# A change to a kernel

A Trainium2 kernel in raw Bass. Each change is traced through the code before it is run; then its result is given, and at the end why.

## The inputs

The reference program's inputs, by name, type and shape:

~~~text
x: float32 [8, 1024, 128]
adj: int32 [8, 1024, 1024]
L0_gnn_W: float32 [256, 128]
L0_gnn_b: float32 [128]
L1_gnn_Wqkv: float32 [384, 128]
L1_gnn_bqkv: float32 [384]
L1_gnn_Wo: float32 [128, 128]
L1_gnn_bo: float32 [128]
L1_gnn_ln1_g: float32 [128]
L1_gnn_ln1_b: float32 [128]
L1_gnn_W1: float32 [512, 128]
L1_gnn_b1: float32 [512]
L1_gnn_W2: float32 [128, 512]
L1_gnn_b2: float32 [128]
L1_gnn_ln2_g: float32 [128]
L1_gnn_ln2_b: float32 [128]
~~~

## The kernel

This version passes the check below. Parts that the changes do not touch are left out, as marked.

~~~python
import concourse.bass as bass
from concourse import mybir
from contextlib import ExitStack
fp32 = mybir.dt.float32
bf16 = mybir.dt.bfloat16
i32 = mybir.dt.int32
ALU = mybir.AluOpType
ACT = mybir.ActivationFunctionType
AX = mybir.AxisListType
B, N, C = 8, 1024, 128
P = 128
T = N // P
HALF = N // 2
TH = T // 2
S = 25
LW = 32
DEST, COUNT = 25, 26
HEADS, D = 8, 16
DFF = 4 * C
FC = DFF // P
EPS = 1e-5
SCALE = 1.0 / D ** 0.5
MASKED = -float(2 ** 100)
GROUP = 4
SPAN = P // GROUP
PAIRS = 2 * T
UNITS = 4
SAFE = (60.0 / SCALE) ** 2
CHUNKS = 8
CW = N // CHUNKS
FINE_SIZES = [6, 8, 10, 12, 18, 25]
SIZES = [8, 12, 16, 20, 25]
Q_PART = [0, 0, 1, 1, 0, 2]
K_PART = [0, 1, 0, 1, 2, 0]
SPLIT = len(Q_PART) * D
SHIFT = 3
MAGIC = float(0x5F3759DF)
CONTEXT_AFTER = {2: 0, 6: 1}
ROWS_AT = {1: 5, 2: 5, 3: 6}
FULL_AT = 49
RANKS_AT = 53
WARM_STATS, WARM_END = 8, 3
NORM_FROM = 12
BARS_FROM = 56
TURN_AT = 57
MASK_EVERY = 4
class Chain:
    def __init__(self, eng, sem):
        self.eng, self.sem, self.n = eng, sem, 0
    def step(self, ins):
        ins.then_inc(self.sem, 1)
        self.n += 1
    def settle(self):
        self.eng.wait_ge(self.sem, self.n)
    def link(self, ins):
        self.step(ins)
        self.settle()
def program(nc, x, adj, L0_W, L0_b, Wqkv, bqkv, Wo, bo, ln1_g, ln1_b, W1, b1, W2, b2, ln2_g, ln2_b, out):
    h_table = nc.dram_tensor("h_table", [N + 1, C], fp32).ap()
    h_rows = nc.dram_tensor("h_rows", [B, N, C], fp32).ap()
    lists = nc.dram_tensor("neighbour_lists", [N, LW], i32).ap()
    pooled = nc.dram_tensor("pooled_rows", [N, C], fp32).ap()
    parts_d = nc.dram_tensor("qk_parts", [3 * 2 * C, N], bf16).ap()
    ctx = ExitStack()
    with ctx:
        def sb(name, shape, dt=fp32):
            return ctx.enter_context(nc.sbuf_tensor(name, shape, dt))
        sem_ids = []
        def sem(name):
            s = ctx.enter_context(nc.semaphore(name))
            sem_ids.append(s.num)
            return s
        identf = sb("identf", [P, P])
        identb = sb("identb", [P, P], bf16)
        negident = sb("negident", [P, P], bf16)
        before = sb("before", [P, P], bf16)
        onesb = sb("onesb", [P, P], bf16)
        ones_row = sb("ones_row", [1, P])
        head_sum = sb("head_sum", [P, HEADS], bf16)
        prio_i = sb("prio_i", [P, N], i32)
        prio = prio_i[:, :].bitcast(fp32)
        node_i = sb("node_i", [P, T], i32)
        level_i = sb("level_i", [P, COUNT], i32)
        level = sb("level", [P, COUNT])
        w_l0 = sb("w_l0", [P, 2, C])
        wqkvT = sb("wqkvT", [P, 3 * C])
        woT = sb("woT", [P, C])
        w1T = sb("w1T", [P, DFF])
        w2T = sb("w2T", [P, FC, C])
        rows = sb("bias_rows", [P, 8, C])
        L0B, BV, BO, G1, B1R, B2, G2, B2R = range(8)
        bqk = sb("bqk", [P, 2])
        b1c = sb("b1c", [P, FC])
        xh = sb("xh", [P, T, C])
        adj_t = sb("adj_t", [P, 2, N], i32)
        adj_m = sb("adj_m", [P, N], i32)
        vals = sb("vals", [P, T, LW])
        lst = sb("lst", [P, T, LW], i32)
        rank_i = sb("rank_i", [P, T], i32)
        onehot = sb("onehot", [P, T, COUNT], bf16)
        above = sb("above", [P, T, COUNT], bf16)
        abovesum = sb("abovesum", [P, COUNT], bf16)
        rprod = sb("rprod", [P, T, COUNT])
        cnt = sb("cnt", [P, T])
        full = sb("full", [P, 1 + T])
        crowded = sb("crowded", [1 + T, 1])
        crowded_i = sb("crowded_i", [1 + T, 1], i32)
        cand = sb("cand", [P, T, CHUNKS * 8])
        left = sb("left", [P, 2, CHUNKS * 8])
        st1 = sb("st1", [P, T, 6]); mv1 = sb("mv1", [P, T, 2]); nw1 = sb("nw1", [P, 5, T])
        st2 = sb("st2", [P, T, 6]); st3 = sb("st3", [P, T, 6])
        mv23 = sb("mv23", [P, 2 * T, 2]); nw23 = sb("nw23", [P, 5, 2 * T])
        mv2, mv3 = mv23[:, 0:T, :], mv23[:, T:2 * T, :]
        nw2, nw3 = nw23[:, :, 0:T], nw23[:, :, T:2 * T]
        lsorted = sb("lsorted", [P, T, LW], i32)
        nb = sb("nb", [P, 2, S, C])
        agg = sb("agg", [P, 2, C])
        x1 = sb("x1", [P, T, C])
        h2 = sb("h2", [P, T, C])
        x1p = sb("x1p", [P, T, C])
        qs = sb("qs", [P, HEADS, N], bf16)
        ks = sb("ks", [P, HEADS, N], bf16)
        va = sb("va", [P, T, HEADS, SPAN])
        m1 = sb("m1", [P, T, N], bf16)
        barred = sb("barred", [P, T, N], bf16)
        ctx_raw = sb("ctx_raw", [P, HALF])
        shr = ctx_raw[0:HEADS * T, 0:P]
        rden = sb("rden", [P, TH, GROUP])
        ctxn = sb("ctxn", [P, T, C])
        shift = sb("shift", [P, HEADS * T])
        shf = sb("shf", [HEADS * T, P])
        shp = sb("shp", [HEADS * T, 3, P], bf16)
        nrm = sb("nrm", [HEADS, 4])
        nflag = sb("nflag", [1, 2])
        nflag_i = sb("nflag_i", [1, 1], i32)
        region = sb("region", [P, 12288])
        def view(at, shape):
            n = 1
            for k in shape:
                n *= k
            v = region[:, at:at + n]
            if len(shape) == 2:
                v = v.rearrange("p (a b) -> p a b", a=shape[0])
            return v
        turned = view(0, [N])
        y2 = view(0, [T, C])
        y = view(1024, [T, C])
        hid = view(2048, [FC, HALF])
        hl = view(4096, [T, C])
        h2T = view(4096, [N])
        sq = region[:, 4096:5120].bitcast(bf16).rearrange("p (a n) -> p a n", a=2)
        hT = view(5120, [N])
        aT = view(6144, [N])
        resid = view(5120, [2, N])
        ag = view(7168, [T, C])
        qkf = view(7168, [2, N])
        parts = region[:, 9216:12288].bitcast(bf16).rearrange("p (j a n) -> p j a n", j=3, a=2)
        keys = view(0, [T, N])
        probs = region[:, 8192:12288].rearrange("p (j a n) -> p j a n", j=4, a=2)
        wstage = region[:, 8192:10240]
        sc = ctx.enter_context(nc.psum_tensor("sc", [P, 4, HALF], fp32))
        cb = ctx.enter_context(nc.psum_tensor("cb", [P, 2, HALF], fp32))
        ax = ctx.enter_context(nc.psum_tensor("ax", [P, 2, HALF], fp32))
        ax0, ax1 = ax[:, 0, :], ax[:, 1, :]
        s_w_in = sem("w_in")
        s_wT_ready = sem("wT_ready")
        s_setup_dve = sem("setup_dve")
        s_zero_out = sem("zero_out")
        s_dve_chain = sem("dve_chain")
        s_x_in = sem("x_in")
        s_rstd1 = sem("rstd1")
        s_h_ready = sem("h_ready")
        s_h_rows_out = sem("h_rows_out")
        s_h_table_out = sem("h_table_out")
        s_adj_in0 = sem("adj_in0")
        s_adj_in1 = sem("adj_in1")
        s_adj_mask_in = sem("adj_mask_in")
        s_adj_used = sem("adj_used")
        s_m1_ready = sem("m1_ready")
        s_full_ready = sem("full_ready")
        s_full_rows = sem("full_rows")
        s_crowded = sem("crowded")
        s_rank_in = sem("rank_in")
        s_rank_counts = sem("rank_counts")
        s_ranks = sem("ranks")
        s_lists_out = sem("lists_out")
        s_lists_in = sem("lists_in")
        s_pool0 = sem("pool0")
        s_pool1 = sem("pool1")
        s_pool2 = sem("pool2")
        s_pool3 = sem("pool3")
        s_pool4 = sem("pool4")
        s_pool5 = sem("pool5")
        s_pool6 = sem("pool6")
        s_pool7 = sem("pool7")
        s_pooled_ready = sem("pooled_ready")
        s_pooled_out0 = sem("pooled_out0")
        s_pooled_out1 = sem("pooled_out1")
        s_nb_used = sem("nb_used")
        s_hl_in = sem("hl_in")
        s_ag_in = sem("ag_in")
        s_x1_in = sem("x1_in")
        s_hT_ready = sem("hT_ready")
        s_hT_sb = sem("hT_sb")
        s_aT_ready = sem("aT_ready")
        s_aT_sb = sem("aT_sb")
        s_lin_ready = sem("lin_ready")
        s_rstd2 = sem("rstd2")
        s_h2_near = sem("h2_near")
        s_h2_far = sem("h2_far")
        s_h2T_ready = sem("h2T_ready")
        s_h2T_sb = sem("h2T_sb")
        s_q_ready = sem("q_ready")
        s_k_ready = sem("k_ready")
        s_v_ready = sem("v_ready")
        s_qk_f = sem("qk_f")
        s_part_ready = sem("part_ready")
        s_mid_ready = sem("mid_ready")
        s_low_ready = sem("low_ready")
        s_parts_out0 = sem("parts_out0")
        s_parts_out1 = sem("parts_out1")
        s_parts_out2 = sem("parts_out2")
        s_qk_in0 = sem("qk_in0")
# ... lines 224 to 263 left out
        s_out_stored = sem("out_stored")
        sem_range = range(min(sem_ids), max(sem_ids) + 1)
        assert len(sem_range) == len(sem_ids)
        def clear_semaphores():
            nc.gpsimd.dma_reset()
            nc.gpsimd.sem_clear(sem_range)
            nc.all_engine_barrier()
        with nc.Block() as block:
            @block.gpsimd
            def _(pool):
# ... lines 274 to 289 left out
                pool.affine_select(out=head_sum[:, :], in_=head_sum[:, :], compare_op=ALU.is_ge, fill=0.0, base=D - 1,
                                   pattern=[[D, HEADS]], channel_multiplier=-1)
                pool.iota(prio_i[:, :], pattern=[[-1, N]], base=N, channel_multiplier=0)
                pool.iota(node_i[:, :], pattern=[[P, T]], base=0, channel_multiplier=1)
                pool.iota(level_i[:, :], pattern=[[1, COUNT]], base=0, channel_multiplier=0).then_inc(s_setup_dve, 1)
            @block.vector
            def _(dve):
                nc.vector.memset(agg[:, 0, :], 0.0)
                nc.vector.memset(lst[:, :, :], 0)
                dve.wait_ge(s_setup_dve, 3)
                nc.vector.tensor_copy(prio, prio_i[:, :])
                nc.vector.tensor_copy(level[:, :], level_i[:, :])
        clear_semaphores()
        def rows_of(t):
            return t[0:N, :].rearrange("(t p) c -> p t c", p=P)
        def moments(ch, src, st, mv, tiles=(0, T), fill=None):
            for h in range(tiles[0] // TH, tiles[1] // TH):
                if fill is not None:
                    fill(h)
                    ch.settle()
                for t in range(h * TH, (h + 1) * TH):
                    ch.step(nc.vector.bn_stats(st[:, t, :], src[:, t, :]))
            ch.settle()
            for t in range(*tiles):
                ch.step(nc.vector.bn_aggr(mv[:, t, :], st[:, t, :]))
            ch.settle()
        def inverse_roots(ch, mv, w, k, done):
            v = mv[:, k, 1]
            ch.step(nc.vector.tensor_scalar(w[:, 0, k], v, EPS, None, ALU.add))
            ch.link(nc.vector.tensor_scalar(w[:, 1, k], v, EPS, 0.5, ALU.add, ALU.mult))
            ch.link(nc.vector.tensor_scalar(w[:, 3, k].bitcast(i32), w[:, 0, k].bitcast(i32), 1, None,
                                            ALU.logical_shift_right))
            ch.link(nc.vector.tensor_scalar(w[:, 2, k].bitcast(i32), w[:, 3, k].bitcast(i32), -1.0, MAGIC,
                                            ALU.mult, ALU.add))
            for _ in range(3):
                ch.link(nc.vector.tensor_tensor(w[:, 3, k], w[:, 2, k], w[:, 2, k], ALU.mult))
                ch.link(nc.vector.tensor_tensor(w[:, 3, k], w[:, 3, k], w[:, 1, k], ALU.mult))
                ch.link(nc.vector.scalar_tensor_tensor(out=w[:, 2, k], in0=w[:, 3, k], scalar=1.5, in1=w[:, 2, k],
                                                       op0=ALU.subtract, op1=ALU.mult))
            ch.step(nc.vector.tensor_scalar(w[:, 4, k], w[:, 2, k], -1.0, None, ALU.mult))
            nc.vector.tensor_tensor(w[:, 3, k], mv[:, k, 0], w[:, 2, k], ALU.mult).then_inc(done, 1)
        def row_stats(ch, src, st, mv, w, done, tiles=(0, T), fill=None):
            moments(ch, src, st, mv, tiles, fill)
            inverse_roots(ch, mv, w, slice(*tiles), done)
        def slot(s, first, pooling, main, post):
            block_ctx = nc.Block()
            block = block_ctx.__enter__()
            OUT = [s_pooled_out0, s_pooled_out1]
            ADJ = [s_adj_in0, s_adj_in1]
            POOL = [s_pool0, s_pool1, s_pool2, s_pool3, s_pool4, s_pool5, s_pool6, s_pool7]
            PARTS_OUT = [s_parts_out0, s_parts_out1, s_parts_out2]
            sizes = SIZES if main else FINE_SIZES
            pieces = [(0, T)] if main else [(0, TH), (TH, T)]
            zbank, hbank = (cb, cb) if main else (sc[:, 0:2, :], sc[:, 2:4, :])
            def hid_bank(i):
                return sc[:, i - 2, :] if main and i in (2, 3) else hbank[:, i % 2, :]
            QK_IN = [s_qk_in0, s_qk_in1]
            QK_LOADS = 2 * len(Q_PART) * 16
            prepare = pooling and not main
            zero_row = first and not pooling
            W_LOADS = 16 * (1 + 3 + 1 + FC + 1 + 8 + 2 + FC)
            @block.sync
            def _(sp):
# ... lines 353 to 367 left out
                def graph(t, b):
                    return t[bass.ds(b, 1), :, :].rearrange("a (t p) c -> p (a t) c", p=P)
# ... lines 370 to 376 left out
                def load_adj(t):
                    if t >= 2:
                        sp.wait_ge(s_adj_used, t - 1)
                    sp.dma_start(adj_t[:, t % 2, :], adj[bass.ds(s + 2, 1), t * P:(t + 1) * P, :].rearrange("a p n -> p (a n)")).then_inc(ADJ[t % 2], 16)
                def load_xh():
                    sp.dma_start(xh[:, :, :], graph(x, s + 2)).then_inc(s_x_in, 16)
                if first and main:
                    load_xh()
# ... lines 385 to 393 left out
                if main:
# ... lines 395 to 411 left out
                    with sp.If(wide > 0):
                        sp.wait_ge(s_gshift_parts, 1)
                        for j in range(3):
                            sp.dma_start(qs[SPLIT + j:SPLIT + j + 1, :, :].rearrange("p h (t n) -> p (h t) n", t=T), shp[:, j, :]).then_inc(s_shift_in, 16)
                if post:
                    for n, (lo, hi) in enumerate(pieces):
                        sp.wait_ge(s_out_ready, n + 1)
                        sp.dma_start(out[bass.ds(s - 1, 1), lo * P:hi * P, :].rearrange("a (t p) c -> p (a t) c", p=P), y2[:, lo:hi, :]).then_inc(s_out_stored, 16)
                if first:
                    for t in range(2, T):
                        load_adj(t)
                    sp.wait_ge(s_h_ready, T)
                    sp.dma_start(graph(h_rows, s + 2), xh[:, :, :]).then_inc(s_h_rows_out, 16)
                    if pooling:
                        sp.wait_ge(s_pooled_ready, T)
                    sp.dma_start(rows_of(h_table), xh[:, :, :]).then_inc(s_h_table_out, 16)
                    sp.wait_ge(s_h_rows_out, 16)
                    sp.wait_ge(s_h_table_out, 16)
                if zero_row:
                    sp.wait_ge(s_zero_out, 16)
                if prepare:
                    sp.wait_ge(s_w_in, W_LOADS)
                if post:
                    sp.wait_ge(s_out_stored, 16 * len(pieces))
            @block.gpsimd
            def _(pool):
                def keep():
                    if post:
                        pool.wait_ge(s_out_ready, 1)
                    pool.wait_ge(s_h2_near, TH)
                    nc.gpsimd.tensor_copy(x1p[:, :, :], x1[:, :, :]).then_inc(s_kept, 1)
# ... lines 443 to 446 left out
                    def send(t):
                        pool.wait_ge(s_pooled_ready, t + 1)
                        pool.indirect_dma_start(out=pooled[:, :], out_offset=bass.IndirectOffsetOnAxis(ap=lsorted[:, t, DEST:DEST + 1], axis=0),
                                                in_=agg[:, t % 2, :], in_offset=None).then_inc(OUT[t % 2], 16)
# ... lines 451 to 454 left out
                        def gather(lo, hi):
                            for k in range(lo, hi):
                                pool.indirect_dma_start(out=nb[:, t % 2, k, :], out_offset=None, in_=h_table[:, :],
                                                        in_offset=bass.IndirectOffsetOnAxis(ap=lsorted[:, t, k:k + 1], axis=0)).then_inc(POOL[t], 16)
# ... lines 459 to 480 left out
            def _(dve):
                ch = Chain(dve, s_dve_chain)
                def add_halves(dst, src, j, ready, used, tiles=(0, T)):
                    for h in range(tiles[0] // TH, tiles[1] // TH):
                        dve.wait_ge(ready, h + 1)
                        ch.step(nc.vector.tensor_tensor(dst[:, h * TH:(h + 1) * TH, :], src[:, h, :].rearrange("p (t c) -> p t c", t=TH),
                                                        rows[:, j:j + 1, :].to_broadcast([P, TH, C]), ALU.add))
                    ch.settle()
                    dve.sem_inc(used, 1)
                def row(j, tiles):
                    return rows[:, j:j + 1, :].to_broadcast([P, tiles[1] - tiles[0], C])
                def scaled(v, g, tiles):
                    for t in range(*tiles):
                        ch.step(nc.vector.tensor_scalar(v[:, t, :], v[:, t, :], nw3[:, 4, t:t + 1], nw3[:, 3, t:t + 1], ALU.mult, ALU.add))
                    ch.settle()
                    k = slice(*tiles)
                    ch.link(nc.vector.tensor_tensor(v[:, k, :], v[:, k, :], row(g, tiles), ALU.mult))
                def residual(n):
                    tiles = pieces[n]
                    def fill(h):
                        dve.wait_ge(s_proj_ready, h + 1)
                        ch.step(nc.vector.scalar_tensor_tensor(out=y[:, h * TH:(h + 1) * TH, :], in0=h2[:, h * TH:(h + 1) * TH, :], scalar=0.0,
                                                               in1=cb[:, h, :].rearrange("p (t c) -> p t c", t=TH), op0=ALU.max, op1=ALU.add))
                    if main:
                        moments(ch, y, st3, mv3, tiles, fill)
                        dve.sem_inc(s_y_filled, 1)
                    else:
                        row_stats(ch, y, st3, mv3, nw3, s_rstd3, tiles, fill)
                        dve.wait_ge(s_rstd3, n + 1)
                def z_rows(n):
                    tiles = pieces[n]
                    k = slice(*tiles)
                    scaled(y, G1, tiles)
                    nc.vector.tensor_tensor(y[:, k, :], y[:, k, :], row(B1R, tiles), ALU.add).then_inc(s_z_ready, 1)
                    dve.wait_ge(s_z_ready, n + 1)
                def finish(n):
                    tiles = pieces[n]
                    k = slice(*tiles)
                    add_halves(y2, ax, B2, s_ffn_ready, s_ffn_used, tiles)
                    ch.link(nc.vector.tensor_tensor(y2[:, k, :], y2[:, k, :], y[:, k, :], ALU.add))
                    row_stats(ch, y2, st3, mv3, nw3, s_rstd4, tiles)
                    dve.wait_ge(s_rstd4, n + 1)
                    scaled(y2, G2, tiles)
                    ch.link(nc.vector.tensor_tensor(y2[:, k, :], y2[:, k, :], row(B2R, tiles), ALU.add))
                    nc.vector.tensor_tensor(y2[:, k, :], y2[:, k, :], x1p[:, k, :], ALU.add).then_inc(s_out_ready, 1)
                def linear():
                    dve.wait_ge(s_x1_in, 16)
                    def fill(h):
                        dve.wait_ge(s_lin_ready, h + 1)
                        v = x1[:, h * TH:(h + 1) * TH, :]
                        ch.step(nc.vector.scalar_tensor_tensor(out=v, in0=sc[:, h, :].rearrange("p (t c) -> p t c", t=TH), scalar=0.0, in1=v,
                                                               op0=ALU.max, op1=ALU.add))
                    moments(ch, x1, st2, mv2, fill=fill)
                def next_h2():
                    dve.wait_ge(s_rstd2, 1)
                    for t in range(TH, T):
                        nc.vector.tensor_scalar(h2[:, t, :], x1[:, t, :], nw2[:, 4, t:t + 1], nw2[:, 3, t:t + 1], ALU.mult, ALU.add).then_inc(s_h2_far, 1)
                def qk_parts():
                    for a in range(2):
                        dve.wait_ge(s_qk_f, 2 * a + 2)
                        nc.vector.tensor_copy(parts[:, 0, a, :], qkf[:, a, :]).then_inc(s_part_ready, 1)
                        dve.wait_ge(s_part_ready, a + 1)
                        ch.link(nc.vector.tensor_tensor(resid[:, a, :], qkf[:, a, :], parts[:, 0, a, :], ALU.subtract))
                        nc.vector.tensor_copy(parts[:, 1, a, :], resid[:, a, :]).then_inc(s_mid_ready, 1)
                        dve.wait_ge(s_mid_ready, a + 1)
                        nc.vector.tensor_tensor(parts[:, 2, a, :], resid[:, a, :], parts[:, 1, a, :], ALU.subtract).then_inc(s_low_ready, 1)
                    bv = rows[:, BV:BV + 1, :].rearrange("p a (h d) -> p a h d", d=D).to_broadcast([P, TH, HEADS, D])
                    for h in range(2):
                        dve.wait_ge(s_v_ready, h + 1)
                        nc.vector.tensor_tensor(va[:, h * TH:(h + 1) * TH, :, 0:D], sc[:, 2 + h, :].rearrange("p (t h d) -> p t h d", t=TH, d=D),
                                                bv, ALU.add).then_inc(s_v_sb, 1)
                def norm_flag():
                    dve.wait_ge(s_norms_ready, 1)
                    ch.link(nc.vector.tensor_reduce(nrm[:, 0:2], sc[0:HEADS, :, :].rearrange("p (a b) n -> p a (b n)", a=2), AX.X, ALU.max))
                    nc.vector.tensor_tensor(nrm[:, 2:3], nrm[:, 0:1], nrm[:, 1:2], ALU.mult).then_inc(s_norms_max, 1)
                    dve.wait_ge(s_norm_row, 1)
                    ch.link(nc.vector.tensor_reduce(nflag[0:1, 0:1], sc[0:1, 0, 0:HEADS], AX.X, ALU.max))
                    nc.vector.tensor_scalar(nflag_i[0:1, 0:1], nflag[0:1, 0:1], SAFE, None, ALU.is_gt).then_inc(s_nflag_ready, 1)
                    dve.wait_ge(s_nflag_ready, 1)
                    return dve.value_load(nflag_i[0:1, 0:1], min_val=0, max_val=1)
                def wide_maxima(wide):
                    with dve.If(wide > 0):
                        for i in range(HEADS * T):
                            dve.wait_ge(s_gscores, i + 1)
                            nc.vector.tensor_reduce(shift[:, i:i + 1], sc[:, 2 * (i % 2):2 * (i % 2) + 2, :].rearrange("p a n -> p (a n)"),
                                                    AX.X, ALU.max).then_inc(s_gmax, 1)
                        dve.wait_ge(s_gmax, HEADS * T)
                        nc.vector.tensor_scalar(shift[:, :], shift[:, :], -1.0, None, ALU.mult).then_inc(s_gshift, 1)
                        dve.wait_ge(s_gshift_row, 1)
                        nc.vector.tensor_copy(shf[:, :], sc[0:HEADS * T, 0, 0:P]).then_inc(s_gshift, 1)
                        dve.wait_ge(s_gshift, 2)
                        nc.vector.tensor_copy(shp[:, 0, :], shf[:, :]).then_inc(s_gshift, 1)
                        dve.wait_ge(s_gshift, 3)
                        nc.vector.tensor_tensor(shr[:, :], shf[:, :], shp[:, 0, :], ALU.subtract).then_inc(s_gshift, 1)
                        dve.wait_ge(s_gshift, 4)
                        nc.vector.tensor_copy(shp[:, 1, :], shr[:, :]).then_inc(s_gshift, 1)
                        dve.wait_ge(s_gshift, 5)
                        nc.vector.tensor_tensor(shp[:, 2, :], shr[:, :], shp[:, 1, :], ALU.subtract).then_inc(s_gshift_parts, 1)
                def list_pair(t0):
                    pair = (t0, t0 + 1)
                    for t in pair:
                        dve.wait_ge(ADJ[t % 2], 16 * (t // 2 + 1))
                        if t == T - 1 and post:
                            dve.wait_ge(s_out_stored, 16)
                        nc.vector.scalar_tensor_tensor(out=keys[:, (t + 1) % T, :], in0=adj_t[:, t % 2, :], scalar=0.0, in1=prio,
                                                       op0=ALU.not_equal, op1=ALU.mult).then_inc(s_adj_used, 1)
                    done = {}
                    for t in pair:
                        dve.wait_ge(s_adj_used, t + 1)
                        for c in range(CHUNKS):
                            ch.step(nc.vector.max(cand[:, t, 8 * c:8 * c + 8], keys[:, (t + 1) % T, c * CW:(c + 1) * CW]))
                        done[t] = ch.n
                    for r in range(4):
                        for t in pair:
                            dve.wait_ge(s_dve_chain, done[t])
                            src = left[:, t % 2, :] if r else cand[:, t, :]
                            ch.step(nc.vector.max(vals[:, t, 8 * r:8 * r + 8], src))
                            done[t] = ch.n
                        if r < 3:
                            for t in pair:
                                dve.wait_ge(s_dve_chain, done[t])
                                src = left[:, t % 2, :] if r else cand[:, t, :]
                                ch.step(nc.vector.match_replace(out=left[:, t % 2, :], in_to_replace=vals[:, t, 8 * r:8 * r + 8], in_values=src, imm_value=0.0))
                                done[t] = ch.n
                    ch.settle()
                def pool_tile(t):
                    if t == 0:
                        dve.wait_ge(s_lists_in, 16)
                    n = dve.value_load(lsorted[0:1, t, COUNT:COUNT + 1], min_val=0, max_val=S)
                    if t >= 2:
                        dve.wait_ge(OUT[t % 2], 16 * (t // 2))
                    for j, m in enumerate(sizes):
                        low = sizes[j - 1] if j else -1
                        with dve.If(n > low):
                            with dve.If(n < (m + 1)):
                                dve.wait_ge(POOL[t], 16 * m)
                                nc.vector.tensor_reduce(agg[:, t % 2, :], nb[:, t % 2, 0:m, :].rearrange("p k c -> p c k"), AX.X, ALU.max).then_inc(s_pooled_ready, 1)
                    dve.wait_ge(s_pooled_ready, t + 1)
                    dve.sem_inc(s_nb_used, 1)
                def find_crowded():
                    eighth = cand[:, :, :].rearrange("p t (c k) -> p t c k", k=8)[:, :, :, 7]
                    ch.link(nc.vector.tensor_reduce(full[:, 1:1 + T], eighth, AX.X, ALU.max))
                    nc.vector.tensor_reduce(full[:, 0:1], full[:, 1:1 + T], AX.X, ALU.max).then_inc(s_full_ready, 1)
                def crowded_tiles():
                    dve.wait_ge(s_full_rows, 1)
                    ch.link(nc.vector.tensor_reduce(crowded[:, :], ax0[0:1 + T, 0:P], AX.X, ALU.max))
                    ch.link(nc.vector.tensor_copy(crowded_i[:, :], crowded[:, :]))
                    any_tile = dve.value_load(crowded_i[0:1, 0:1], min_val=0, max_val=N)
                    with dve.If(any_tile > 0):
                        for t in range(T):
                            again = dve.value_load(crowded_i[1 + t:2 + t, 0:1], min_val=0, max_val=N)
                            key = keys[:, (t + 1) % T, :]
                            with dve.If(again > 0):
                                for r in range(4):
                                    v = vals[:, t, 8 * r:8 * r + 8]
                                    nc.vector.max(v, key).then_inc(s_crowded, 1)
                                    dve.wait_ge(s_crowded, 8 * t + 2 * r + 1)
                                    nc.vector.match_replace(out=key, in_to_replace=v, in_values=key, imm_value=0.0).then_inc(s_crowded, 1)
                                    dve.wait_ge(s_crowded, 8 * t + 2 * r + 2)
                            with dve.If(again < 1):
                                dve.sem_inc(s_crowded, 8)
                def make_lists():
                    ch.link(nc.vector.tensor_scalar(rprod[:, :, 0:S], vals[:, :, 0:S], 0.0, None, ALU.is_gt))
                    ch.link(nc.vector.tensor_reduce(cnt[:, :], rprod[:, :, 0:S], AX.X, ALU.add))
                    levels = level[:, :].rearrange("p (a v) -> p a v", a=1).to_broadcast([P, T, COUNT])
                    counts = cnt[:, :].rearrange("p (t a) -> p t a", a=1).to_broadcast([P, T, COUNT])
                    ch.step(nc.vector.tensor_tensor(above[:, :, :], counts, levels, ALU.is_gt))
                    ch.link(nc.vector.tensor_tensor(onehot[:, :, :], counts, levels, ALU.is_equal))
                    ch.link(nc.vector.tensor_reduce(rprod[:, 0, :], above[:, :, :].rearrange("p t v -> p v t"), AX.X, ALU.add))
                    nc.vector.tensor_copy(abovesum[:, :], rprod[:, 0, :]).then_inc(s_rank_in, 1)
                    ch.step(nc.vector.tensor_scalar(lst[:, :, 0:S], vals[:, :, 0:S], -1.0, float(N), ALU.mult, ALU.add))
                    ch.link(nc.vector.tensor_copy(lst[:, :, DEST:DEST + 1], node_i[:, :].rearrange("p (t a) -> p t a", a=1)))
                    nc.vector.tensor_copy(lst[:, :, COUNT:COUNT + 1], cnt[:, :].rearrange("p (t a) -> p t a", a=1)).then_inc(s_ranks, 1)
                def list_ranks():
                    dve.wait_ge(s_rank_counts, 1)
                    dve.wait_ge(s_rank_in, 1)
                    dve.wait_ge(s_ranks, 1)
                    ch.link(nc.vector.tensor_tensor(rprod[:, :, :], ax1[:, 0:T * COUNT].rearrange("p (t v) -> p t v", t=T), onehot[:, :, :], ALU.mult))
                    ch.link(nc.vector.tensor_reduce(cnt[:, :], rprod[:, :, :], AX.X, ALU.add))
                    nc.vector.tensor_copy(rank_i[:, :], cnt[:, :]).then_inc(s_ranks, 1)
                def context(u):
                    qh, g = divmod(u, 2)
                    dve.wait_ge(s_ctxT_raw, u + 1)
                    c = ax0.rearrange("p (t g d) -> p t g d", t=TH, g=GROUP)
                    ch.link(nc.vector.reciprocal(rden[:, :, :], c[:, :, :, D]))
                    r = rden[:, :, :].rearrange("p t (g a) -> p t g a", a=1).to_broadcast([P, TH, GROUP, D])
                    o = ctxn[:, qh * TH:(qh + 1) * TH, g * GROUP * D:(g + 1) * GROUP * D].rearrange("p t (g d) -> p t g d", d=D)
                    nc.vector.tensor_tensor(o, c[:, :, :, 0:D], r, ALU.mult).then_inc(s_ctxn_ready, 1)
                if prepare:
                    nc.vector.memset(qs[96:128, :, :].rearrange("p h n -> p (h n)").bitcast(i32), 0)
                    nc.vector.memset(ks[96:128, :, :], 1.0)
                    nc.vector.memset(va[:, :, :, :], 1.0)
                    for g in range(3):
                        dve.wait_ge(s_wT_ready, g + 1)
                        if g == 0:
                            nc.vector.tensor_copy(wqkvT[:, :], sc[:, 0, 0:3 * C])
                            nc.vector.tensor_copy(woT[:, :], sc[:, 0, 3 * C:4 * C])
                        elif g == 1:
                            nc.vector.tensor_copy(w1T[:, :], sc[:, 1, :])
                        else:
                            nc.vector.tensor_copy(w2T[:, :, :], sc[:, 2, :].rearrange("p (c o) -> p c o", c=FC))
                def bar_rows(kt):
                    dve.wait_ge(s_bar_counts, kt + 1)
                    nc.vector.scalar_tensor_tensor(out=barred[:, kt, 0:HALF], in0=ax1, scalar=0.5, in1=m1[:, kt, 0:HALF],
                                                   op0=ALU.add, op1=ALU.is_gt).then_inc(s_bar_ready, 1)
                if post and main:
                    residual(0)
                if main:
                    linear()
                    inverse_roots(ch, mv23, nw23, slice(0, 2 * T if post else T), s_rstd2)
                    next_h2()
                if post and main:
                    z_rows(0)
                if main:
                    qk_parts()
                if pooling and main:
                    pool_tile(0)
                if prepare:
                    dve.wait_ge(s_x_in, 16)
                    row_stats(ch, xh, st1, mv1, nw1, s_rstd1)
                if main:
                    wide = norm_flag()
                    wide_maxima(wide)
                if pooling and main:
                    pool_tile(1)
                if post and not main:
                    for n in range(2):
                        residual(n)
                        z_rows(n)
                if post:
                    for n in range(len(pieces)):
                        finish(n)
                if first and main:
                    dve.wait_ge(s_x_in, 16)
                    row_stats(ch, xh, st1, mv1, nw1, s_rstd1)
                if pooling and main:
                    pool_tile(2)
                for t in range(0, T, 2):
                    if first:
                        list_pair(t)
                    if pooling:
                        pool_tile(t // 2 + (3 if main else 0))
                    if main and t in CONTEXT_AFTER:
                        context(CONTEXT_AFTER[t])
# ... lines 725 to 729 left out
                if first and not pooling:
                    dve.wait_ge(s_x_in, 16)
                    row_stats(ch, xh, st1, mv1, nw1, s_rstd1)
                if pooling:
                    for t in range(T if main else TH, T):
                        pool_tile(t)
                if main:
# ... lines 737 to 741 left out
                if main:
                    context(3)
                    with dve.If(wide > 0):
                        nc.vector.memset(qs[96:128, :, :].rearrange("p h n -> p (h n)").bitcast(i32), 0)
            @block.scalar
            def _(act):
                def norm(dst, src, func, w, t, done):
                    nc.scalar.activation(dst[:, t, :], src[:, t, :], func, bias=w[:, 3, t:t + 1], scale=w[:, 4, t:t + 1]).then_inc(done, 1)
                def half_out(dst, src, h, ready, done, func=ACT.Copy):
                    act.wait_ge(ready, h + 1)
                    nc.scalar.activation(dst[:, h * HALF:(h + 1) * HALF], src[:, h, :], func).then_inc(done, 1)
                def halves_out(dst, src, ready, done, func=ACT.Copy):
                    for h in range(2):
                        half_out(dst, src, h, ready, done, func)
                def late_tile(kt):
                    act.wait_ge(s_late_counts, kt + 1)
                    nc.scalar.activation(barred[:, kt, HALF:N], cb[:, kt % 2, :], ACT.Relu, bias=1.0, scale=-1.0).then_inc(s_late_ready, 1)
                def load_mask(t):
                    if t:
                        act.wait_ge(s_m1_ready, t)
                    act.dma_start(adj_m[:, :], adj[bass.ds(s + 1, 1), t * P:(t + 1) * P, :].rearrange("a p n -> p (a n)")).then_inc(s_adj_mask_in, 16)
                def mask_tile(t):
                    act.wait_ge(s_adj_mask_in, 16 * (t + 1))
                    if t == 0 and main:
                        act.wait_ge(s_late_counts, T)
                    nc.scalar.activation(m1[:, t, :], adj_m[:, :], ACT.Relu).then_inc(s_m1_ready, 1)
                def bar_tile(kt):
                    act.wait_ge(s_bar_counts, kt + 1)
                    nc.scalar.activation(barred[:, kt, 0:HALF], ax1, ACT.Relu, bias=1.0, scale=-1.0).then_inc(s_bar_ready, 1)
                def first_norm(t):
                    if t == 0:
                        act.wait_ge(s_rstd1, 1)
                    norm(xh, xh, ACT.Relu, nw1, t, s_h_ready)
                if pooling:
                    load_mask(0)
                if post:
                    act.wait_ge(s_ctxT_ready, 1)
                    nc.scalar.activation(turned[:, HALF:N], sc[:, 1, :], ACT.Copy).then_inc(s_ctxT_sb, 1)
# ... lines 780 to 793 left out
                def hidden(i):
                    h, c = divmod(i, FC)
                    act.wait_ge(s_hid_ready, i + 1)
                    if h == 1:
                        act.wait_ge(s_ffn_ready, 1)
                    nc.scalar.activation(hid[:, c, :], hid_bank(i), ACT.Relu, bias=b1c[:, c:c + 1]).then_inc(s_hid_sb, 1)
                if post and main:
                    halves_out(turned, zbank, s_zT_ready, s_zT_sb)
                def hidden_half(h):
                    if not main:
                        half_out(turned, zbank, h, s_zT_ready, s_zT_sb)
                    for i in range(h * FC, (h + 1) * FC):
                        hidden(i)
                if post:
                    hidden_half(0)
                if main:
                    act.wait_ge(s_qk_f, 4)
                    act.wait_ge(s_v_ready, 2)
                    nc.scalar.activation(sq, qkf, ACT.Square).then_inc(s_sq_ready, 1)
                if post:
                    hidden_half(1)
                if main:
                    for u in range(UNITS):
                        for j in range(PAIRS):
# ... lines 818 to 822 left out
                            if i == TURN_AT + 1:
                                if first:
                                    act.wait_ge(s_rank_in, 1)
                                if post:
                                    act.wait_ge(s_out_stored, 16)
                                act.wait_ge(s_near_turned, 1)
# ... lines 829 to 842 left out
                    nc.scalar.activation(ctx_raw[:, :], cb[:, 1, :], ACT.Copy).then_inc(s_ctx_sb, 1)
                else:
                    if first:
                        for t in range(T):
# ... lines 847 to 855 left out
            def _(pe):
                def keep_warm(bank, n):
                    for _ in range(n):
                        nc.tensor.matmul(bank, onesb[:, :], barred[:, 0, 0:HALF], start=True, stop=True)
                def bias_rows(banks, j):
                    for h in range(2):
                        nc.tensor.matmul(banks[:, h, :], ones_row[:, :], rows[0:1, j:j + 1, :].to_broadcast([1, TH, C]), start=True, stop=False)
                def transposes(dst, src, h, done):
                    for t in range(TH):
                        last = nc.tensor.transpose(dst[:, t * C:(t + 1) * C], src[:, h * TH + t, :], identf[:, :])
                    last.then_inc(done, 1)
                def count_edges(o, half, kt, done):
                    nc.tensor.matmul(o, identb[:, :], m1[:, kt, half * HALF:(half + 1) * HALF], start=True, stop=False)
                    if kt // TH == half:
                        a = kt % TH * P
                        nc.tensor.matmul(o[:, a:a + P], identb[:, :], identb[:, :], start=False, stop=False)
                    for j in range(TH):
                        last = nc.tensor.matmul(o[:, j * P:(j + 1) * P], m1[:, half * TH + j, kt * P:(kt + 1) * P], identb[:, :],
                                                start=False, stop=(j == TH - 1))
                    last.then_inc(done, 1)
                def bar_counts(kt):
                    pe.wait_ge(s_m1_ready, max(kt + 1, TH))
                    if kt:
                        pe.wait_ge(s_bar_ready, kt)
                    elif main and post:
                        pe.wait_ge(s_ffn_used, 1)
                    count_edges(ax1, 0, kt, s_bar_counts)
                def bar_edges(kt):
                    if kt == 0:
                        pe.wait_ge(s_m1_ready, T)
                        if post:
                            pe.wait_ge(s_ffn_used, 1)
                        if first:
                            pe.wait_ge(s_ranks, 2)
                    else:
                        pe.wait_ge(s_bar_ready, kt)
                    for j in range(TH):
# ... lines 893 to 897 left out
                def late_counts(kt):
                    if kt >= 2:
                        pe.wait_ge(s_late_ready, kt - 1)
                    elif post:
                        pe.wait_ge(s_y_filled, 1)
                    count_edges(cb[:, kt % 2, :], 1, kt, s_late_counts)
                def full_rows():
                    pe.wait_ge(s_full_ready, 1)
                    if main:
                        pe.wait_ge(s_ctxn_ready, 2)
                    nc.tensor.transpose(ax0[0:1 + T, 0:P], full[:, :], identf[:, :]).then_inc(s_full_rows, 1)
                def rank_counts():
                    pe.wait_ge(s_rank_in, 1)
                    if not main and pooling:
                        pe.wait_ge(s_bar_ready, T)
                    for t in range(T):
                        o = ax1[:, t * COUNT:(t + 1) * COUNT]
                        nc.tensor.matmul(o, onesb[:, :], abovesum[:, :], start=True, stop=False)
                        for e in range(t):
                            nc.tensor.matmul(o, onesb[:, :], onehot[:, e, :], start=False, stop=False)
                        last = nc.tensor.matmul(o, before[:, :], onehot[:, t, :], start=False, stop=True)
                    last.then_inc(s_rank_counts, 1)
# ... lines 920 to 936 left out
                def contexts(i):
                    u, kt = divmod(i, T)
                    g = u % 2
                    if kt == 0 and u >= 2:
                        pe.wait_ge(s_ctx_sb, u - 1)
                    pe.wait_ge(s_probs_ready, 2 * i + 2)
                    for a in range(GROUP):
                        last = nc.tensor.matmul(cb[SPAN * a:SPAN * (a + 1), u % 2, :], va[:, kt, g * GROUP + a, :],
                                                probs[:, (2 * i + a // 2) % 4, a % 2, :], start=(kt == 0), stop=(kt == T - 1))
                    last.then_inc(s_pv_done, 1)
                def context_rows(u):
                    pe.wait_ge(s_ctx_sb, u + 1)
                    if u:
                        pe.wait_ge(s_ctxn_ready, u)
                    elif post:
                        pe.wait_ge(s_ffn_used, 1)
                    if u == 3:
# ... lines 954 to 959 left out
                def turn_z():
                    pe.wait_ge(s_late_ready, T)
                    pe.wait_ge(s_z_ready, 1)
                    for h in range(2):
                        transposes(zbank[:, h, :], y, h, s_zT_ready)
                def hidden(i):
                    h, c = divmod(i, FC)
                    if i in (0, FC):
                        pe.wait_ge(s_zT_sb, 2 if main else h + 1)
                    if main and i in (2, 3):
                        pe.wait_ge(s_qk_f, 4)
                    elif i >= 2:
                        pe.wait_ge(s_hid_sb, i - 1)
                    nc.tensor.matmul(hid_bank(i), w1T[:, c * P:(c + 1) * P], turned[:, h * HALF:(h + 1) * HALF], start=True, stop=True).then_inc(s_hid_ready, 1)
                def forward(h):
                    pe.wait_ge(s_hid_sb, (h + 1) * FC)
                    if main:
                        pe.wait_ge(s_qk_f, 2)
                    for t in range(TH):
                        for c in range(FC):
                            last = nc.tensor.matmul(ax[:, h, t * C:(t + 1) * C], hid[:, c, t * P:(t + 1) * P], w2T[:, c, :], start=(c == 0), stop=(c == FC - 1))
                    last.then_inc(s_ffn_ready, 1)
# ... lines 982 to 988 left out
                def project():
                    bias_rows(cb, BO)
                    for h in range(2):
                        if h == 1:
                            pe.wait_ge(s_ctxT_sb, 1)
                        for t in range(TH):
                            cols = slice((h * TH + t) * P, (h * TH + t + 1) * P)
                            last = nc.tensor.matmul(cb[:, h, t * C:(t + 1) * C], turned[:, cols], woT[:, :], start=False, stop=(t == TH - 1))
                        last.then_inc(s_proj_ready, 1)
                if post:
                    transposes(sc[:, 1, :], ctxn, 1, s_ctxT_ready)
                    project()
                if main:
# ... lines 1002 to 1026 left out
                    for h in range(2):
                        nc.tensor.matmul(sc[:, h, :], wqkvT[:, C:2 * C], h2T[:, h * HALF:(h + 1) * HALF], start=True, stop=True).then_inc(s_k_ready, 1)
                    if post:
                        turn_z()
                    for h in range(2):
# ... lines 1032 to 1034 left out
                        last.then_inc(s_v_ready, 1)
                if post:
                    if not main:
                        pe.wait_ge(s_z_ready, 1)
# ... lines 1039 to 1042 left out
                if main:
# ... lines 1044 to 1048 left out
                    last.then_inc(s_norms_ready, 1)
                if post and not main:
                    pe.wait_ge(s_z_ready, 2)
                    transposes(zbank[:, 1, :], y, 1, s_zT_ready)
                if post:
                    for i in range(FC, 2 * FC):
                        hidden(i)
                if main:
                    pe.wait_ge(s_norms_max, 1)
                    nc.tensor.transpose(sc[0:1, 0, 0:HEADS], nrm[:, 2:3], identf[0:HEADS, 0:HEADS]).then_inc(s_norm_row, 1)
                if post:
                    forward(1)
                if main:
# ... lines 1062 to 1103 left out
                    keep_warm(ax1, WARM_END)
                else:
                    if pooling:
                        for kt in range(T):
# ... lines 1108 to 1121 left out
_INS = ['x', 'adj', 'L0_gnn_W', 'L0_gnn_b', 'L1_gnn_Wqkv', 'L1_gnn_bqkv', 'L1_gnn_Wo', 'L1_gnn_bo', 'L1_gnn_ln1_g', 'L1_gnn_ln1_b',
        'L1_gnn_W1', 'L1_gnn_b1', 'L1_gnn_W2', 'L1_gnn_b2', 'L1_gnn_ln2_g', 'L1_gnn_ln2_b']
_OUTS = [((B, N, C), 'float32')]
def kernel(**inputs):
    import numpy as _np
    import concourse.bacc as _bacc
    from concourse import mybir as _mybir
    from concourse.bass_utils import run_bass_kernel_spmd as _run
    nc = _bacc.Bacc("TRN2", target_bir_lowering=False, num_devices=1)
    arrays, args = {}, []
    for name in _INS:
        a = _np.ascontiguousarray(inputs[name])
        arrays[f"in_{name}_dram"] = a
        args.append(nc.dram_tensor(f"in_{name}_dram", a.shape, _mybir.dt.from_np(a.dtype), kind="ExternalInput").ap())
    for i, (shape, dtype) in enumerate(_OUTS):
        dt = _mybir.dt.from_np(_np.dtype(dtype))
        args.append(nc.dram_tensor(f"out_{i}_dram", shape, dt, kind="ExternalOutput").ap())
    program(nc, *args)
# ... lines 1140 to 1142 left out
~~~

## The check

Each version is built for the chip and then run in the instruction-level simulator with its race detector on. The run must end, and the outputs must be finite and agree with the reference within bounds. A version can fail by a data race, a semaphore race, a deadlock, NaN or inf, wrong values, a read of memory that it has not written, or a refusal by the build. The simulator fills memory that was never written with NaN and refuses most reads of bytes that still belong to an earlier tile.

## Change 1, to the kernel above

~~~diff
--- before.py
+++ after.py
@@ -3,6 +3,7 @@
 from contextlib import ExitStack
 fp32 = mybir.dt.float32
 bf16 = mybir.dt.bfloat16
+fp16 = mybir.dt.float16
 i32 = mybir.dt.int32
 ALU = mybir.AluOpType
 ACT = mybir.ActivationFunctionType
@@ -77,8 +78,9 @@
         onesb = sb("onesb", [P, P], bf16)
         ones_row = sb("ones_row", [1, P])
         head_sum = sb("head_sum", [P, HEADS], bf16)
-        prio_i = sb("prio_i", [P, N], i32)
-        prio = prio_i[:, :].bitcast(fp32)
+        region = sb("region", [P, 12288])
+        prio_i = region[:, 0:1024].bitcast(i32)
+        prio = sb("prio", [P, N], fp16)[:, :]
         node_i = sb("node_i", [P, T], i32)
         level_i = sb("level_i", [P, COUNT], i32)
         level = sb("level", [P, COUNT])
@@ -91,10 +93,10 @@
         L0B, BV, BO, G1, B1R, B2, G2, B2R = range(8)
         bqk = sb("bqk", [P, 2])
         b1c = sb("b1c", [P, FC])
-        xh = sb("xh", [P, T, C])
+        xh = view(9000, [T, C]) if 0 else sb("xh", [P, T, C])
         adj_t = sb("adj_t", [P, 2, N], i32)
         adj_m = sb("adj_m", [P, N], i32)
-        vals = sb("vals", [P, T, LW])
+        vals = sb("vals", [P, T, LW], fp16)
         lst = sb("lst", [P, T, LW], i32)
         rank_i = sb("rank_i", [P, T], i32)
         onehot = sb("onehot", [P, T, COUNT], bf16)
@@ -105,8 +107,8 @@
         full = sb("full", [P, 1 + T])
         crowded = sb("crowded", [1 + T, 1])
         crowded_i = sb("crowded_i", [1 + T, 1], i32)
-        cand = sb("cand", [P, T, CHUNKS * 8])
-        left = sb("left", [P, 2, CHUNKS * 8])
+        cand = sb("cand", [P, T, CHUNKS * 8], fp16)
+        left = sb("left", [P, 2, CHUNKS * 8], fp16)
         st1 = sb("st1", [P, T, 6]); mv1 = sb("mv1", [P, T, 2]); nw1 = sb("nw1", [P, 5, T])
         st2 = sb("st2", [P, T, 6]); st3 = sb("st3", [P, T, 6])
         mv23 = sb("mv23", [P, 2 * T, 2]); nw23 = sb("nw23", [P, 5, 2 * T])
@@ -133,7 +135,6 @@
         nrm = sb("nrm", [HEADS, 4])
         nflag = sb("nflag", [1, 2])
         nflag_i = sb("nflag_i", [1, 1], i32)
-        region = sb("region", [P, 12288])
         def view(at, shape):
             n = 1
             for k in shape:
@@ -155,7 +156,7 @@
         ag = view(7168, [T, C])
         qkf = view(7168, [2, N])
         parts = region[:, 9216:12288].bitcast(bf16).rearrange("p (j a n) -> p j a n", j=3, a=2)
-        keys = view(0, [T, N])
+        keys = region[:, 0:4096].bitcast(fp16).rearrange("p (a b) -> p a b", a=T)
         probs = region[:, 8192:12288].rearrange("p (j a n) -> p j a n", j=4, a=2)
         wstage = region[:, 8192:10240]
         sc = ctx.enter_context(nc.psum_tensor("sc", [P, 4, HALF], fp32))
@@ -580,15 +581,15 @@
                     pair = (t0, t0 + 1)
                     for t in pair:
                         dve.wait_ge(ADJ[t % 2], 16 * (t // 2 + 1))
-                        if t == T - 1 and post:
+                        if t >= T - 2 and post:
                             dve.wait_ge(s_out_stored, 16)
-                        nc.vector.scalar_tensor_tensor(out=keys[:, (t + 1) % T, :], in0=adj_t[:, t % 2, :], scalar=0.0, in1=prio,
+                        nc.vector.scalar_tensor_tensor(out=keys[:, (t + 2) % T, :], in0=adj_t[:, t % 2, :], scalar=0.0, in1=prio,
                                                        op0=ALU.not_equal, op1=ALU.mult).then_inc(s_adj_used, 1)
                     done = {}
                     for t in pair:
                         dve.wait_ge(s_adj_used, t + 1)
                         for c in range(CHUNKS):
-                            ch.step(nc.vector.max(cand[:, t, 8 * c:8 * c + 8], keys[:, (t + 1) % T, c * CW:(c + 1) * CW]))
+                            ch.step(nc.vector.max(cand[:, t, 8 * c:8 * c + 8], keys[:, (t + 2) % T, c * CW:(c + 1) * CW]))
                         done[t] = ch.n
                     for r in range(4):
                         for t in pair:
@@ -629,7 +630,7 @@
                     with dve.If(any_tile > 0):
                         for t in range(T):
                             again = dve.value_load(crowded_i[1 + t:2 + t, 0:1], min_val=0, max_val=N)
-                            key = keys[:, (t + 1) % T, :]
+                            key = keys[:, (t + 2) % T, :]
                             with dve.If(again > 0):
                                 for r in range(4):
                                     v = vals[:, t, 8 * r:8 * r + 8]
~~~

### Trace

1. Hunks in order.
 - `fp16 = mybir.dt.float16`: a new dtype name.
 - `region` is allocated earlier. `prio_i` becomes `region[:, 0:1024].bitcast(i32)`, and `prio` becomes its own [P, 1024] fp16 tensor.
 - `xh = view(9000, ...) if 0 else sb(...)`: an expression with a dead arm.
 - `vals`, `cand` and `left` become fp16.
 - The old `region` line goes.
 - `keys` becomes fp16 over `region[:, 0:4096]`.
 - `list_pair`: the slot changes from `(t + 1) % T` to `(t + 2) % T`, and the `s_out_stored` wait applies at `t >= T - 2`.
 - `crowded_tiles`: the same new slot index.

2. Names. `sb` is defined before `region` is now allocated, and `view` still finds `region` when called. Does the `xh` line call `view` before its `def`? The condition is the constant 0, so only `sb("xh", [P, T, C])` is evaluated and `xh` is unchanged.

3. Space and alignment. `region` keeps 12288*4 = 49152 bytes. The separate priority buffer goes from 4096 to 2048 bytes, `vals` from 1024 to 512, `cand` from 2048 to 1024, and `left` from 512 to 256. The total shrinks. Before `region` in a row stand sizes such as 256, 512 and 16 bytes (`head_sum` is 8 bf16), all multiples of 4, so the fp32 start of `region` is aligned.

4. Shape of `keys`. 4096 fp32 words hold 8192 fp16 elements, and T*N = 8*1024 = 8192, so the rearrange with a=8 gives b=1024. One slot is 512 words.

5. Values. The iota gives N - n, so 1024 down to 1. fp16 has an 11-bit significand and holds every integer up to 2048 exactly, so priorities stay distinct. A key is (adj != 0) * prio, either 0 or one of these. `max` only selects, and `match_replace` writes 0.0. Then `lst` is -v + 1024, computed in fp32 from an exact v and written to int32. The lists match the earlier ones, and the zero padding still gives index 1024, the extra row of `h_table`.

6. Setup. Who writes `prio` before its first read? Pool runs `pool.iota(prio_i[:, :], ...)`, then the `node_i` and `level_i` iotas, and the last carries `.then_inc(s_setup_dve, 1)`. DVE does `dve.wait_ge(s_setup_dve, 3)` and then `tensor_copy(prio, prio_i[:, :])`. Each Q7 core takes its share of instructions in order, and an instruction completes when all eight cores have finished, so the last iota's increment covers the first. The copy converts int32 to fp16 through the fp32 datapath, exactly for these values. The first consumer is `list_pair` in a later block, after `clear_semaphores()` with its `all_engine_barrier()`.

7. Could another access to region words 0..1023 overlap `prio_i`? The printed setup block has only Pool and DVE code, and the printed DVE lines touch `agg`, `lst`, `prio` and `level`. Lines 274 to 289 are left out and nothing is assumed of them. Every later user (`turned`, `y2`, `keys`) runs in slots after the barrier. The int32 data is dead once the copy is done.

8. Slots of `keys` by hand, in region words:
 - t=0: slot 2, 1024..1535; t=1: slot 3, 1536..2047.
 - t=2 and 3: slots 4 and 5, 2048..3071.
 - t=4 and 5: slots 6 and 7, 3072..4095.
 - t=6: slot 0, 0..511; t=7: slot 1, 512..1023.
 Eight distinct slots, so no tile overwrites another's keys before `crowded_tiles` reads them. That function uses the same `(t + 2) % T`, so tile 7 rereads slot 1, which is what was written.

9. Overlap with `y` (1024..2047). With post and main, t=0 and t=1 write there. `list_pair(0)` follows `finish(0)` on DVE. `finish` waits for `s_ffn_ready`, which stands behind `hidden`, `turned` and PE's transposes of `y`; DVE's own last read of `y` is in the `ch.link` add onto `y2`, which is settled. Does this area get written sooner than before? No: t=0 formerly covered all of 1024..2047.

10. Overlap with `hid` (2048..4095). PE reads `hid` in `forward(0)` and `forward(1)`, each ending in `last.then_inc(s_ffn_ready, 1)`; `add_halves` waits for both, 1 then 2. Tiles 2 to 5 write only after that. Words 4096..8191, formerly keys of t=3 to 6, are no longer written by keys at all, which removes accesses from `hl`, `h2T`, `hT`, `aT` and `ag`.

11. Overlap with `y2` (0..1023). Here the new order matters: t=6 now writes 0..511 while the output store may still be reading. The guard `if t >= T - 2 and post: dve.wait_ge(s_out_stored, 16)` stands in front of the t=6 write and again in front of t=7. In a main slot `pieces` is `[(0, T)]`, so one DMA raises the semaphore to 16, and only the full 16 means it has finished. That closes the write after read.

12. Can that earlier wait deadlock? SP issues the store after `s_out_ready` 1, raised by `finish`, which precedes every `list_pair`. The store stands in SP's code ahead of `load_adj(2)`. Nothing the store needs comes from DVE work at t=6. No semaphore count changes: `s_adj_used` still receives one increment per tile and reaches 8.

13. `turned` (0..1023) near the end of the slot. ACT at `i == TURN_AT + 1` waits `s_rank_in` 1 when `first`, raised in `make_lists` from `abovesum`. The only key readers, the `max` calls in `list_pair` and the crowded loop, feed `vals` ahead of `make_lists`. The exact call order around lines 725 to 729 is left out. The end of the keys' life is as it was, and words 0..1023 belonged to keys at that time already. The crowded loop rewrites keys in place, with a wait on `s_crowded` after each step.

14. Slots without post: no `y2` store is outstanding, so the guard is rightly absent. In the prepare slot `wstage` lies at 8192..10239, above the new keys.

15. Operand rules. `scalar_tensor_tensor` takes int32 in0, fp16 in1 and fp16 output, all SBUF; VectorE computes in fp32 and converts at both ends. Every fp16 slice begins at an even byte. `find_crowded` reduces fp16 `cand` by max into fp32 `full`, so the fp32 transpose with `identf` is unaffected; the sum into `cnt` in `make_lists` is over fp32 `rprod`. No fp16 add-accumulation arises. For `max` and `match_replace` on fp16 the Trainium skill does not say which dtypes are taken; it names them as VectorE instructions, and both sides of the match share fp16.

16. Same-engine ordering on DVE. `max` on keys waits `s_adj_used >= t + 1`; the rounds wait on `done[t]`. At t=6 that is 7, raised by the writer itself, and no read of `cand`, `left` or `vals` loses its wait. Nothing was removed apart from buffer bytes.

17. Weighing. No race, hang or value change follows from the printed lines. The riskiest new access is the t=6 key write into 0..511 over the `y2` being stored, closed by `if t >= T - 2 and post`. What remains is a possible refusal of fp16 in `max` or `match_replace`, on which no line speaks. The forecast is a pass.

Verdict before the run: it passes the check (chance of passing: 84 in 100).

### Result

The version passed the check.

## Why change 1 passed

A near version failed with a data race:

~~~text
RaceCondition: Single-core race (core 0)
WRITE(region) without proper synchronization with prior op READ(region) that updates out_stored to 16, but this WRITE only waited on out_stored >= 0. The prior op is SDMA packets on HWDGE queue of SP (qSPDynamicHW) engines 0,1,2,3,4,5,6,7,8,9,10,11,12,13,14,15 (#130 on engine 0).
[cut]
~~~

From that version to this one:

~~~diff
--- before.py
+++ after.py
@@ -582,7 +582,7 @@
                     for t in pair:
                         dve.wait_ge(ADJ[t % 2], 16 * (t // 2 + 1))
-                        if t == T - 1 and post:
+                        if t >= T - 2 and post:
                             dve.wait_ge(s_out_stored, 16)
-                        nc.vector.scalar_tensor_tensor(out=keys[:, (t + 1) % T, :], in0=adj_t[:, t % 2, :], scalar=0.0, in1=prio,
+                        nc.vector.scalar_tensor_tensor(out=keys[:, (t + 2) % T, :], in0=adj_t[:, t % 2, :], scalar=0.0, in1=prio,
                                                        op0=ALU.not_equal, op1=ALU.mult).then_inc(s_adj_used, 1)
                     done = {}
@@ -590,5 +590,5 @@
                         dve.wait_ge(s_adj_used, t + 1)
                         for c in range(CHUNKS):
-                            ch.step(nc.vector.max(cand[:, t, 8 * c:8 * c + 8], keys[:, (t + 1) % T, c * CW:(c + 1) * CW]))
+                            ch.step(nc.vector.max(cand[:, t, 8 * c:8 * c + 8], keys[:, (t + 2) % T, c * CW:(c + 1) * CW]))
                         done[t] = ch.n
                     for r in range(4):
@@ -631,5 +631,5 @@
                         for t in range(T):
                             again = dve.value_load(crowded_i[1 + t:2 + t, 0:1], min_val=0, max_val=N)
-                            key = keys[:, (t + 1) % T, :]
+                            key = keys[:, (t + 2) % T, :]
                             with dve.If(again > 0):
                                 for r in range(4):
~~~

With fp16, a `keys` slot is 512 words of `region`, so `y2 = view(0, [T, C])`, words 0 to 1023, now covers slots 0 and 1. The store of `y2` in `sp.dma_start(out[...], y2[:, lo:hi, :])` still reads those words when DVE goes on to `list_pair`.

This version puts tile t in slot `(t + 2) % T`, so only t=6 (words 0 to 511) and t=7 (512 to 1023) land on `y2`. Both pass `if t >= T - 2 and post: dve.wait_ge(s_out_stored, 16)`.

The near version kept `(t + 1) % T` and `t == T - 1`. There t=7 took slot 0 behind the wait, but t=0 took slot 1, words 512 to 1023, with no wait. The message reports just that kind of pair: a WRITE of `region` that "only waited on out_stored >= 0" against a READ by SP's queue. It does not name the writing instruction; t=0 is likely.

In the fp32 kernel a slot was 1024 words, so t=0 began at 1024 and t=7 alone covered `y2`; the old lines fitted that size.

The deciding rule comes from the message and the code: a write over bytes that a DMA reads must be ordered after that DMA's read, here by a wait on that DMA's semaphore. The Trainium skill's DMA page adds that only the full 16 marks completion.

The trace in hindsight. Steps 8 and 11 decided it: the slots in words, then the wait in front of t=6 and t=7. Recounted, slot 0 is 0 to 511, slot 1 is 512 to 1023, and t=0 starts at 1024.



The result settles step 15's doubt for build and simulator: fp16 `max` and `match_replace` were accepted. On a chip they are not run. Steps 7 and 13 leaned partly on left-out lines; the pass shows no conflict there in the simulator. Step 11 counts one store only where `main` holds; the calls of `slot` are not printed.

To carry over. When an element type shrinks in a buffer that shares memory with another, recompute which slots overlay the other view, and check that every slot that does stands behind the wait, not only the one that did before.
